# A change to a kernel

A Trainium2 kernel in raw Bass. Each change is traced through the code before it is run; then its result is given, and at the end why.

## The inputs

From the reference program:

~~~python
kernel_name = 'mk_gnn_resnorm_d4_gnn_r32_3bca52'
~~~

The reference program's inputs, by name, type and shape:

~~~text
x: float32 [3125, 128]
src: int32 [100000]
dst: int32 [100000]
edge_attr_16: float32 [100000, 16]
edge_attr_32: float32 [100000, 32]
edge_type_9: int32 [100000]
L0_gnn_Wl1: float32 [128, 128]
L0_gnn_bl1: float32 [128]
L0_gnn_Wr1: float32 [128, 128]
L0_gnn_Wl2: float32 [128, 128]
L0_gnn_bl2: float32 [128]
L0_gnn_Wr2: float32 [128, 128]
L1_gnn_W_msg: float32 [128, 128]
L1_gnn_b_msg: float32 [128]
L1_gnn_edge_embed: float32 [9, 128]
L1_gnn_W_ih: float32 [384, 128]
L1_gnn_W_hh: float32 [384, 128]
L1_gnn_b_ih: float32 [384]
L1_gnn_b_hh: float32 [384]
L2_gnn_vn_emb: float32 [1, 128]
L2_gnn_conv_edge_w: float32 [3, 16, 128]
L2_gnn_conv_edge_b: float32 [3, 128]
L2_gnn_conv_w1: float32 [3, 128, 256]
L2_gnn_conv_b1: float32 [3, 256]
L2_gnn_conv_w2: float32 [3, 256, 128]
L2_gnn_conv_b2: float32 [3, 128]
L2_gnn_bn_gamma: float32 [3, 128]
L2_gnn_bn_beta: float32 [3, 128]
L2_gnn_vn_w1: float32 [2, 128, 256]
L2_gnn_vn_b1: float32 [2, 256]
L2_gnn_vn_g1: float32 [2, 256]
L2_gnn_vn_be1: float32 [2, 256]
L2_gnn_vn_w2: float32 [2, 256, 128]
L2_gnn_vn_b2: float32 [2, 128]
L2_gnn_vn_g2: float32 [2, 128]
L2_gnn_vn_be2: float32 [2, 128]
L3_gnn_Wl0: float32 [128, 128]
L3_gnn_bl0: float32 [128]
L3_gnn_Wr0: float32 [128, 128]
L3_gnn_br0: float32 [128]
L3_gnn_We0: float32 [32, 128]
L3_gnn_att0: float32 [4, 32]
L3_gnn_b0: float32 [128]
L3_gnn_g0: float32 [128]
L3_gnn_be0: float32 [128]
L3_gnn_Wl1: float32 [128, 128]
L3_gnn_bl1: float32 [128]
L3_gnn_Wr1: float32 [128, 128]
L3_gnn_br1: float32 [128]
L3_gnn_We1: float32 [32, 128]
L3_gnn_att1: float32 [4, 32]
L3_gnn_b1: float32 [128]
L3_gnn_g1: float32 [128]
L3_gnn_be1: float32 [128]
L3_gnn_Wl2: float32 [128, 128]
L3_gnn_bl2: float32 [128]
L3_gnn_Wr2: float32 [128, 128]
L3_gnn_br2: float32 [128]
L3_gnn_We2: float32 [32, 128]
L3_gnn_att2: float32 [1, 128]
L3_gnn_b2: float32 [128]
L3_gnn_g2: float32 [128]
L3_gnn_be2: float32 [128]
~~~

## The kernel

This version passes the check below. Parts that the changes do not touch are left out, as marked.

~~~python
import concourse.bass as bass
from concourse import mybir
from contextlib import ExitStack
F32, I32 = mybir.dt.float32, mybir.dt.int32
ALU, ACT, AX = mybir.AluOpType, mybir.ActivationFunctionType, mybir.AxisListType
P = 128
D = 128
N, E = 3125, 100000
TILES = -(-N // P)
NP = TILES * P
CH = 4
GE = CH * P
GROUPS = -(-E // GE)
CHUNKS = GROUPS * CH
EP = GROUPS * GE
STEPS = GROUPS + TILES - 1
RING = 8
PEEL = 12
NSG = STEPS + 4
NSP = STEPS + 12
BF16 = mybir.dt.bfloat16
TYPES = 9
CROWS = GROUPS // 2
BIG = 1e30
EPS = 1e-5
INV = (1.0 + EPS) ** -0.5
COLS = [(a, min(512, NP - a)) for a in range(0, NP, 512)]
DVE_SHARE, ACT_SHARE = 72, 96
AHEAD = 7
assert (STEPS - PEEL) % (2 * RING) == 0 and NSG % (2 * RING) == 0 and CHUNKS % CROWS == 0
VEC_COLS = ["L2_gnn_vn_emb", "L2_gnn_conv_b1", "L2_gnn_conv_b2", "L2_gnn_bn_gamma", "L2_gnn_bn_beta", "L2_gnn_vn_b1",
            "L2_gnn_vn_g1", "L2_gnn_vn_be1", "L2_gnn_vn_b2", "L2_gnn_vn_g2", "L2_gnn_vn_be2", "L1_gnn_b_ih", "L1_gnn_b_hh",
            "L3_gnn_g0", "L3_gnn_be0", "L3_gnn_g1", "L3_gnn_be1"]
VEC_ROWS = (["L0_gnn_bl1", "L0_gnn_bl2", "L3_gnn_g2", "L3_gnn_be2"]
            + [f"L3_gnn_{v}{l}" for l in range(3) for v in ("bl", "br", "att", "b")])
def stages():
    whole = lambda *names: [(*n, False) for n in names]
    pieces = lambda *names: [(*n, True) for n in names]
    def norm(name):
        return pieces(("dve", f"{name} norm stats"), ("act", f"{name} norm root"), ("dve", f"{name} norm out"))
    yield from whole(("pool", "constants"), ("dve", "step tables 1"), ("pe", "sum of tile ends"),
                     ("dve", "step tables 2"))
    yield from pieces(("pe", "transpose x"), ("act", "x transposed"))
    yield from whole(("dve", "step order"))
    for l in (1, 2):
# ... lines 46 to 82 left out
ORDER = list(stages())
ENGINE = {name: engine for engine, name, _ in ORDER}
TURNS = {name: sum(not s[2] for s in ORDER[:k]) for k, (_, name, _) in enumerate(ORDER)}
PIECES = {name: sum(s[2] for s in ORDER[:k]) for k, (_, name, _) in enumerate(ORDER)}
def build(nc, a, out):
    ctx = ExitStack()
    with ctx:
        def sb(name, shape, dt=F32):
            return ctx.enter_context(nc.sbuf_tensor(name, shape, dt))
        def sem(name):
            return ctx.enter_context(nc.semaphore(name))
        res = sb("res", [P, NP])
        ht = sb("ht", [P, NP])
        agg = sb("agg", [P, NSP * 16])
        hr = sb("hr", [P, NP])
        w1 = sb("w1", [P, NP])
        w2 = sb("w2", [P, NP])
        xrb = sb("xrb", [P, TILES * 3 * D], BF16)
        right_parts = xrb[:, :].rearrange("p (t k f) -> p k t f", k=3, f=D)
        xr = xrb[:, :].bitcast(F32)
        cnt = xr[0:TYPES + 1, :]
        rdeg = sb("rdeg", [P, TILES])
        halves = sb("halves", [P, TILES, 6])
        st = sb("st", [P, TILES, 2])
        root, rstd = sb("root", [P, TILES]), sb("rstd", [P, TILES])
        eps = sb("eps", [P, 1])
        rden = sb("rden", [P, TILES, 4])
        mx = sb("mx", [P, TILES * 4])
        ident = sb("ident", [P, P])
        identb = sb("identb", [P, P], BF16)
        iota_d = sb("iota_d", [P, P])
        iota_t = sb("iota_t", [P, TYPES])
        iota_s = sb("iota_s", [P, NSP])
        pcol = sb("pcol", [P, 3])
        ones = sb("ones", [P, P])
        selcnt = sb("selcnt", [TYPES + 1, 1])
        ends, endi, past_g = hr[:, 2000:2000 + GROUPS], hr[0:TILES - 1, 2200:2200 + GROUPS].bitcast(I32), \
            hr[:, 2400:2400 + GROUPS]
        past, gstep = hr[:, 2600:2600 + NSP], hr[:, 2900:2900 + NSP]
        gl = sb("gl", [P, 1])
        tstep = sb("tstep", [P, NSP])
        tile_i = sb("tile_i", [1, NSP], I32)
        group_i = sb("group_i", [1, NSP], I32)
        idx_in = xr[:, 0:3 * CHUNKS].bitcast(I32).rearrange("p (k c) -> p k c", k=3)
        packed = w1[:, 0:GROUPS * 16]
        fields = agg
        fview = fields[:, :].rearrange("p (s f c) -> p s f c", f=4, c=CH)
        src_i = sb("src_i", [P, NSP * CH], I32)
        dloc = sb("dloc", [P, NSP * CH])
        last = sb("last", [P, NSP * CH])
        etype = hr[:, 1024:1024 + NSP * CH]
        src_g = sb("src_g", [P, CHUNKS + 2 * CH], I32)
        taken_g = sb("taken_g", [1, GROUPS])
        taken_i = sb("taken_i", [1, GROUPS], I32)
        need_i = sb("need_i", [1, NSP], I32)
        slot_i = sb("slot_i", [1, NSP], I32)
        RW = CHUNKS // CROWS * P
        rows_i = hr[0:CROWS, 0:RW].bitcast(I32)
        rows_f = w2[0:CROWS, 0:RW]
        pen = w2[0:CROWS, RW:2 * RW]
        Gall = sb("gathered_rows", [P, RING * CH * D])
        G = [Gall[:, i * CH * D:(i + 1) * CH * D] for i in range(RING)]
        OH = [sb(f"OH{i}", [P, CH * P]) for i in range(RING)]
        OHB = [sb(f"OHB{i}", [P, CH * P], BF16) for i in range(2)]
        TOH = [sb(f"TOH{i}", [P, CH, TYPES + 1]) for i in range(2)]
# ... lines 148 to 150 left out
        WT = [hr[:, RING * P + i * CH * 132:RING * P + (i + 1) * CH * 132] for i in range(2)]
# ... lines 152 to 155 left out
        OHTB = [hr[:, 2592 + i * 256:2592 + (i + 1) * 256].bitcast(BF16) for i in range(2)]
        idx8 = [sb(f"idx8{i}", [P, 2 * CH], I32) for i in range(RING)]
# ... lines 158 to 176 left out
        W = {}
# ... lines 178 to 187 left out
        ps = ctx.enter_context(nc.psum_tensor("ps", [P, 4096], F32))
        def bank(i, n=512, p=P):
            return ps[0:p, 512 * i:512 * i + n]
        turned = bank(0, CH * P // 2).bitcast(BF16)
        table = nc.dram_tensor("node_table", (NP, D), F32, kind="Internal").ap()
        pen_rows = nc.dram_tensor("penalty_rows", (GROUPS * 16, P), F32, kind="Internal").ap()
# ... lines 194 to 200 left out
        plink = sem("plink")
# ... lines 202 to 207 left out
        before = dict(rows=0, listed=0, gathered=[0] * RING)
# ... lines 209 to 224 left out
        EDGES = []
        SUM = {p: sems(p, "rows_out") for p in ("sage 1 edges", "sage 2 edges", "gru edges")}
        GIN = [sems(f"gin {l} edges", "projected", "summed", "rectified", rows=1) for l in range(3)]
        GAT = [sems(f"gat {l} edges", "turned", "onehot_t", "projected", "summed", "leaky", "attended", "score",
# ... lines 229 to 232 left out
        ALL = [*SUM.values(), *GIN, *GAT]
        HEADS = [4, 4, 1]
        def begin(eng, name):
            if TURNS[name]:
                eng.wait_ge(turn, TURNS[name])
            if PIECES[name]:
                for p in range(len(COLS)):
                    eng.wait_ge(piece[p], PIECES[name])
        def by_piece(eng, name):
            assert (name, True) in [s[1:] for s in ORDER]
            eng.wait_ge(turn, TURNS[name])
            for p, (c, w) in enumerate(COLS):
                if PIECES[name]:
                    eng.wait_ge(piece[p], PIECES[name])
                yield p, slice(c, c + w), range(c // P, (c + w) // P)
        STORES = 16 * 4
        PASS_TABLES = ("sage 2 edges", "gru edges", *[f"gin {l} edges" for l in range(3)],
                       *[f"gat {l} edges" for l in range(3)])
        IN_TABLE = {name: STORES + 16 * len(COLS) * (k + 1) for k, name in enumerate(PASS_TABLES)}
        block = ctx.enter_context(nc.Block())
        def held(eng, semaphore, value):
            if not (isinstance(value, int) and value < 1):
                eng.wait_ge(semaphore, value)
        def on(s):
            return not isinstance(s, int) or s >= 0
        def walk(eng, body, ahead=0, rounds=1, each_turn=None):
            for s in range(-ahead, PEEL):
                body(s, s % RING)
            span = rounds * RING
            with eng.Fori(0, (STEPS - PEEL) // span) as j:
                if each_turn:
                    each_turn()
                for k in range(PEEL, PEEL + span):
                    body(j * span + k, k % RING)
        def landed(s, u, S, what):
            n, before = (CH, S["gathered before"][u]) if what == "gathered" else (S["rows"], S["rows before"])
            return (s - u) * (16 * n // RING) + (16 * n + before)
        @block.sync
        def _(sp):
            sp.dma_start(src_g[:, 0:CHUNKS], a["src_cols"]).then_inc(lists_in, 16)
            sp.dma_start(endi[:, :], a["dst_ends"].to_broadcast([TILES - 1, GROUPS])).then_inc(lists_in, 16)
            for k, name in enumerate(("dst_cols", "next_cols", "type_cols")):
                sp.dma_start(idx_in[:, k, :], a[name]).then_inc(lists_in, 16)
            sp.dma_start(rows_i[:, :], a["dst_rows"].rearrange("(p k) e -> p (k e)", p=CROWS)).then_inc(lists_in, 16)
            sp.dma_start(res[:, :].rearrange("p (t f) -> p t f", f=D),
                         a["x"].rearrange("(t p) f -> p t f", p=P)).then_inc(loaded, 16)
            for dst, src in loads:
                sp.dma_start(dst, src).then_inc(loaded, 16)
            def store(made, x, dst):
                for p, (c, w) in enumerate(COLS):
                    sp.wait_ge(piece[p], PIECES[made] + 1)
                    t = c // P
                    sp.dma_start(dst[t * P:t * P + w].rearrange("(t p) f -> p t f", p=P),
                                 x[:, c:c + w].rearrange("p (t f) -> p t f", f=D)).then_inc(stored, 16)
            def edge_rows(S, l_at, depth, parts):
                sp.wait_ge(stored, IN_TABLE[l_at])
                def load(s, u):
                    g = sp.value_load(group_i[0:1, bass.ds(s, 1)], min_val=0, max_val=GROUPS - 1)
                    held(sp, S["projected"], s - depth + 1)
                    if "scanned" in S:
                        held(sp, S["scanned"], s - RING + 1)
                    parts(g, u)
# ... lines 295 to 305 left out
            for l in range(3):
                store(f"gin {l} rows out", hr, table)
                def gin_parts(g, u, l=l):
                    sp.dma_start(ea1[u % 4][0:64, :], a["ea16"][bass.ds(g * 64, 64), :]).then_inc(GIN[l]["edge_data"][u], 16)
                edge_rows(GIN[l], f"gin {l} edges", 4, gin_parts)
            for l in range(3):
                store(f"gat {l} left out", hr, table)
                H = HEADS[l]
                def gat_parts(g, u, l=l, H=H):
                    sp.dma_start(ea4[u][:, :], a["ea32"][bass.ds(g * P, P), :]).then_inc(GAT[l]["edge_data"][u], 16)
                    sp.dma_start(pn[u][0:CH * H, :],
                                 pen_rows[bass.ds(g * 16, CH * H), :]).then_inc(GAT[l]["edge_data"][u], 16)
                edge_rows(GAT[l], f"gat {l} edges", RING, gat_parts)
            for p, (c, w) in enumerate(COLS):
# ... lines 320 to 323 left out
                else:
                    assert w == P
                    sp.dma_start(out[c:N], res[0:N - c, c:c + w]).then_inc(stored, 16)
            sp.wait_ge(stored, IN_TABLE["gat 2 edges"] + 16 * len(COLS))
        @block.gpsimd
        def _(pool):
            n = 0
            def link(ins):
                nonlocal n
                n += 1
                ins.then_inc(plink, 1)
                pool.wait_ge(plink, n)
            for m in (ident, ones, selcnt):
                pool.memset(m[:, :], 0.0 if m is not ones else 1.0).then_inc(plink, 1)
                n += 1
            pool.memset(eps[:, :], EPS)
            pool.memset(src_g[:, CHUNKS:CHUNKS + 2 * CH], 0).then_inc(plink, 1)
            n += 1
            for i in range(2):
                pool.memset(TOH[i][:, :, :], 1.0)
            for i in range(4):
                pool.memset(ea1[i][:, :], 1.0)
            pool.wait_ge(plink, n)
            link(pool.affine_select(out=ident[:, :], in_=ident[:, :], compare_op=ALU.not_equal, fill=1.0, base=0,
                                    pattern=[[-1, P]], channel_multiplier=1))
            link(pool.affine_select(out=selcnt[:, :], in_=selcnt[:, :], compare_op=ALU.not_equal, fill=1.0, base=-TYPES,
                                    pattern=[[0, 1]], channel_multiplier=1))
            exact = dict(allow_small_or_imprecise_dtypes=True)
            pool.iota(iota_d[:, :], [[1, P]], base=0, channel_multiplier=0, **exact)
            pool.iota(iota_t[:, :], [[1, TYPES]], base=0, channel_multiplier=0, **exact)
            pool.iota(iota_s[:, :], [[1, NSP]], base=0, channel_multiplier=0, **exact)
            pool.iota(pcol[:, 0:1], [[0, 1]], base=0, channel_multiplier=1, **exact)
            pool.iota(pcol[:, 1:2], [[0, 1]], base=P, channel_multiplier=P, **exact).then_inc(turn, 1)
            def order_fields(s):
                g = pool.value_load(group_i[0:1, bass.ds(s, 1)], min_val=0, max_val=GROUPS - 1)
                pool.tensor_copy(fields[:, bass.ds(s * 16, 16)], packed[:, bass.ds(g * 16, 16)]).then_inc(fcopy, 1)
            for S, name in zip(ALL, EDGES):
                src = a["x"] if name == "sage 1 edges" else table
                attention = "rows before" in S and "turned" in S
                index = src_i if attention else src_g
                if name == "sage 1 edges":
                    pool.wait_ge(lists_in, 16 * n_lists)
                else:
                    pool.wait_ge(stored, IN_TABLE[name])
                def list_rows(k, slot, S=S, index=index):
                    pool.tensor_copy(idx8[slot][:, :], index[:, bass.ds(k * 2 * CH, 2 * CH)]).then_inc(S["listed"], 1)
                def fetch_rows(slot, part, S=S, src=src):
                    for i in range(part * CH, (part + 1) * CH):
                        q = (2 * slot + part) % RING
                        pool.indirect_dma_start(
                            out=G[q][:, (i % CH) * D:(i % CH + 1) * D], out_offset=None, in_=src[:, :],
                            in_offset=bass.IndirectOffsetOnAxis(ap=idx8[slot][:, i:i + 1], axis=0),
                        ).then_inc(S["gathered"][q], 16)
                def fetch_steps(k, slot, S=S, list_rows=list_rows, fetch_rows=fetch_rows):
                    held(pool, S["weighted"], 2 * k + 2 - RING)
                    pool.wait_ge(S["listed"], k + (1 + S["listed before"]))
                    list_rows(k + 1, (slot + 1) % RING)
                    for part in range(2):
                        fetch_rows(slot, part)
                def announce(k, slot, S=S):
                    for part in range(2):
                        q = (2 * slot + part) % RING
                        pool.wait_ge(S["gathered"][q], (k * 2 + (part - q)) * (16 * CH // RING)
                                     + (16 * CH + S["gathered before"][q]))
                    pool.sem_inc(S["landed"], 2)
                def fetch_groups(k, slot, S=S, list_rows=list_rows, fetch_rows=fetch_rows, announce=announce):
                    if not (isinstance(k, int) and k < RING // 2):
                        done = pool.value_load(taken_i[0:1, bass.ds(k * 2 + (1 - RING), 1)], min_val=1, max_val=STEPS)
                        pool.wait_ge(S["summed"] if "summed" in S else S["rows_out"], done)
                        pool.sem_inc(pairs_begun, 1)
                    pool.wait_ge(S["listed"], k + (1 + S["listed before"]))
                    list_rows(k + 1, (slot + 1) % RING)
                    fetch_rows(slot, 0)
                    if not (isinstance(k, int) and k < 1):
                        announce(k - 1, (slot - 1) % RING)
                    fetch_rows(slot, 1)
                pairs, fetch = (NSG // 2, fetch_steps) if attention else (GROUPS // 2, fetch_groups)
                peeled = RING + pairs % RING
# ... lines 402 to 416 left out
        def _(act):
            n = 0
            def stage(name):
                assert ENGINE[name] == "act"
                begin(act, name)
            def pieces(name):
                assert ENGINE[name] == "act"
                return by_piece(act, name)
            def root_of(name):
                for p, _, ts in pieces(name):
                    act.activation(root[:, ts.start:ts.stop], st[:, ts.start:ts.stop, 1], ACT.Sqrt,
                                   bias=eps[:, 0:1]).then_inc(piece[p], 1)
            def out_of_psum(name, dst, func=ACT.Copy, **more):
                for p, cs, _ in pieces(name):
                    if func == ACT.Copy:
                        act.copy(dst[:, cs], ps[:, cs]).then_inc(piece[p], 1)
                    else:
                        act.activation(dst[:, cs], ps[:, cs], func, **more).then_inc(piece[p], 1)
            def order_fields(s):
                g = act.value_load(group_i[0:1, bass.ds(s, 1)], min_val=0, max_val=GROUPS - 1)
                act.copy(fields[:, bass.ds(s * 16, 16)], packed[:, bass.ds(g * 16, 16)]).then_inc(fcopy, 1)
# ... lines 438 to 441 left out
            def copy_rows(name):
                S = SUM[name]
                begin(act, name)
                def body(s, u):
                    need = act.value_load(need_i[0:1, bass.ds(s, 1)], min_val=1, max_val=GROUPS)
                    at = act.value_load(slot_i[0:1, bass.ds(s, 1)], min_val=0, max_val=(RING - 1) * CH * D)
                    held(act, S["scattered"], s - RING + 1)
                    act.wait_ge(S["landed"], need + S["passes before"] * GROUPS)
                    act.copy(rows[u], Gall[:, bass.ds(at, CH * D)]).then_inc(S["rows_out"], 1)
                walk(act, body)
            out_of_psum("x transposed", ht)
            act.wait_ge(stored, STORES)
            for l in (1, 2):
                copy_rows(f"sage {l} edges")
                for p, cs, _ in pieces(f"sage {l} relu"):
                    act.activation(hr[:, cs], w1[:, cs], ACT.Relu).then_inc(piece[p], 1)
                if l == 2:
                    root_of("sage norm root")
# ... lines 460 to 468 left out
            for l in range(3):
                out_of_psum(f"gin {l} rows out", hr)
                S = GIN[l]
                begin(act, f"gin {l} edges")
                def rectify(s, u, S=S):
                    act.wait_ge(S["summed"], s + 1)
                    act.activation(rows[u], rows[u], ACT.Relu).then_inc(S["rectified"], 1)
# ... lines 476 to 492 left out
            for l in range(3):
                H = HEADS[l]
                C = D // H
                S = GAT[l]
# ... lines 497 to 539 left out
        def _(pe):
            def stage(name):
                assert ENGINE[name] == "pe"
                begin(pe, name)
            def pieces(name):
                assert ENGINE[name] == "pe"
                return by_piece(pe, name)
            def transpose_all(name, x):
                for p, _, ts in pieces(name):
                    for t in ts:
                        m = pe.transpose(ps[:, t * P:(t + 1) * P], x[:, t * P:(t + 1) * P], ident[:, :])
                    m.then_inc(piece[p], 1)
            def rows_of(name, xt, w):
                for p, _, ts in pieces(name):
                    for t in ts:
                        m = pe.matmul(ps[:, t * P:(t + 1) * P], xt[:, t * P:(t + 1) * P], w, start=True, stop=True)
                    m.then_inc(piece[p], 1)
            def features_of(name, *terms):
                for p, cs, _ in pieces(name):
                    for k, (w, x) in enumerate(terms):
                        m = pe.matmul(ps[:, cs], w, x[:, cs], start=(k == 0), stop=(k == len(terms) - 1))
                    m.then_inc(piece[p], 1)
            def scatter(s, u, S):
                if not (isinstance(s, int) and s < 2):
                    pe.wait_ge(S["added"], s - 1)
                for c in range(CH):
                    m = pe.matmul(bank(u % 2, P), rows[u][:, c * D:(c + 1) * D], OH[u][:, c * P:(c + 1) * P],
                                  start=(c == 0), stop=(c == CH - 1))
                return m
            stage("sum of tile ends")
            pe.matmul(bank(1, GROUPS, 1), ones[0:TILES - 1, 0:1], past_g[0:TILES - 1, :], start=True, stop=True)
            pe.matmul(bank(0, NSP), ones[0:TILES - 1, :], past[0:TILES - 1, :], start=True, stop=True).then_inc(turn, 1)
            pe.wait_ge(loaded, 16 * n_loads)
            transpose_all("transpose x", res)
            for l in (1, 2):
                S = SUM[f"sage {l} edges"]
                begin(pe, f"sage {l} edges")
                def body(s, u, S=S, l=l):
                    pe.wait_ge(S["rows_out"], s + 1)
                    pe.wait_ge(S["onehot"], s + 1)
                    m = scatter(s, u, S)
                    if l == 1:
                        for c in range(CH):
                            m = pe.matmul(bank(2 + u % 2, P, TYPES + 1), TOH[u % 2][:, c, :],
                                          OH[u][:, c * P:(c + 1) * P], start=(c == 0), stop=(c == CH - 1))
                    m.then_inc(S["scattered"], 1)
# ... lines 586 to 594 left out
            S = SUM["gru edges"]
            begin(pe, "gru edges")
            def body(s, u):
                pe.wait_ge(S["rows_out"], s + 1)
                pe.wait_ge(S["onehot"], s + 1)
                scatter(s, u, S).then_inc(S["scattered"], 1)
# ... lines 601 to 609 left out
            for l in range(3):
                transpose_all(f"gin {l} rows", ht)
                S = GIN[l]
                begin(pe, f"gin {l} edges")
                def project(s, u, S=S, l=l):
                    pe.wait_ge(S["edge_data"][u], landed(s, u, S, "rows"))
                    if not (isinstance(s, int) and s < 2):
                        pe.wait_ge(S["summed"], s - 1)
                    pe.matmul(bank(2 + u % 2), ea1[u % 4][:, :], W["L2_conv_edge"][:, l * CH * D:(l + 1) * CH * D],
                              start=True, stop=True).then_inc(S["projected"], 1)
                project(0, 0)
                def body(s, u, S=S, project=project):
                    project(s + 1, (u + 1) % RING)
                    pe.wait_ge(S["onehot"], s + 1)
                    pe.wait_ge(S["rectified"], s + 1)
                    scatter(s, u, S).then_inc(S["scattered"], 1)
# ... lines 626 to 643 left out
            for l in range(3):
                H = HEADS[l]
                C = D // H
                KH = CH * H
                S = GAT[l]
# ... lines 649 to 655 left out
                def project(s, u, S=S, l=l):
                    t = pe.value_load(tile_i[0:1, bass.ds(s, 1)], min_val=0, max_val=TILES - 1)
                    right = [xrb[:, bass.ds(t * (3 * D) + k * D, D)] for k in range(3)]
                    pe.wait_ge(S["edge_data"][u], landed(s, u, S, "rows"))
                    held(pe, S["summed"], s - 1)
                    pe.matmul(term[u % 2], ea4[u], W[f"L3_gnn_We{l}"][:, :], start=True, stop=False)
                    pe.wait_ge(S["onehot_t"], s + 1)
                    for c in range(CH):
                        for k in range(3):
                            m = pe.matmul(term[u % 2][:, c * D:(c + 1) * D], OHTB[u % 2][:, c * P:(c + 1) * P],
                                          right[k], start=False, stop=(c == CH - 1 and k == 2))
                    m.then_inc(S["projected"], 1)
# ... lines 668 to 708 left out
        def _(dve):
            n = 0
            def link(ins):
                nonlocal n
                n += 1
                ins.then_inc(dlink, 1)
                dve.wait_ge(dlink, n)
            def stage(name):
                assert ENGINE[name] == "dve"
                begin(dve, name)
            def pieces(name):
                assert ENGINE[name] == "dve"
                return by_piece(dve, name)
            def tiled(x):
                return x.rearrange("p (t f) -> p t f", f=D)
            def per_row(name, n):
                return W[name][:, None, :].to_broadcast([P, n, D])
            def row_stats(p, ts, x):
                for t in ts:
                    ins = dve.bn_stats(halves[:, t, :], x[:, t * D:(t + 1) * D])
                link(ins)
                for t in ts:
                    ins = dve.bn_aggr(st[:, t, :], halves[:, t, :])
                ins.then_inc(piece[p], 1)
            def norm_out(name, dst, x):
                for p, _, ts in pieces(name):
                    link(dve.reciprocal(rstd[:, ts.start:ts.stop], root[:, ts.start:ts.stop]))
                    for t in ts:
                        ins = dve.tensor_scalar(dst[:, t * D:(t + 1) * D], x[:, t * D:(t + 1) * D], st[:, t, 0:1],
                                                rstd[:, t:t + 1], ALU.subtract, ALU.mult)
                    ins.then_inc(piece[p], 1)
            def one_hot(s, u, S):
                dve.tensor_tensor(OH[u][:, :].rearrange("p (c d) -> p c d", d=P),
                                  dloc[:, bass.ds(s * CH, CH)][:, :, None].to_broadcast([P, CH, P]),
                                  iota_d[:, None, :].to_broadcast([P, CH, P]), ALU.is_equal).then_inc(S["onehot"], 1)
            def finish(S):
                if "landed" in S:
                    dve.wait_ge(S["landed"], GROUPS * (1 + S["passes before"]))
                for q in range(RING):
                    if "landed" not in S:
                        dve.wait_ge(S["gathered"][q], landed(NSG - RING + q, q, S, "gathered"))
                    if "rows" in S:
                        dve.wait_ge(S["edge_data"][q], landed(NSG - RING + q, q, S, "rows"))
                dve.wait_ge(S["added"], STEPS)
                dve.sem_inc(turn, 1)
            stage("step tables 1")
            dve.wait_ge(lists_in, 16 * n_lists)
            link(dve.tensor_copy(ends[0:TILES - 1, :], endi[:, :]))
            link(dve.tensor_scalar(pcol[:, 2:3], pcol[:, 0:1], float(P - 1), None, ALU.is_equal))
            link(dve.tensor_scalar(ends[0:TILES - 1, :], ends[0:TILES - 1, :], pcol[0:TILES - 1, 1:2], None, ALU.is_lt))
            link(dve.tensor_reduce(gl[0:TILES - 1, :], ends[0:TILES - 1, :], AX.X, ALU.add))
            link(dve.tensor_scalar(past_g[0:TILES - 1, :], iota_s[0:TILES - 1, 0:GROUPS], gl[0:TILES - 1, 0:1], None,
                                   ALU.is_ge))
            link(dve.tensor_tensor(gl[0:TILES - 1, :], gl[0:TILES - 1, :], pcol[0:TILES - 1, 0:1], ALU.add))
            dve.tensor_scalar(past[0:TILES - 1, :], iota_s[0:TILES - 1, :], gl[0:TILES - 1, 0:1], None,
                              ALU.is_gt).then_inc(turn, 1)
            stage("step tables 2")
            link(dve.tensor_copy(tstep[:, :], bank(0, NSP)))
            link(dve.tensor_tensor(gstep[:, :], iota_s[:, :], tstep[:, :], ALU.subtract))
            link(dve.tensor_scalar(gstep[:, :], gstep[:, :], float(GROUPS - 1), None, ALU.min))
            link(dve.tensor_copy(tile_i[0:1, :], tstep[0:1, :]))
            link(dve.tensor_copy(group_i[0:1, :], gstep[0:1, :]))
            link(dve.tensor_scalar(gstep[0:1, :], gstep[0:1, :], 1.0, None, ALU.add))
            link(dve.tensor_copy(need_i[0:1, :], gstep[0:1, :]))
            link(dve.tensor_scalar(slot_i[0:1, :], group_i[0:1, :], RING - 1, (CH * D).bit_length() - 1,
                                   ALU.bitwise_and, ALU.logical_shift_left))
            link(dve.tensor_tensor(taken_g[:, :], bank(1, GROUPS, 1), iota_s[0:1, 0:GROUPS], ALU.add))
            link(dve.tensor_scalar(taken_i[:, :], taken_g[:, :], 1.0, None, ALU.add))
            pk = packed.rearrange("p (g f c) -> p f g c", f=4, c=CH)
            def chunks(x):
                return x.rearrange("p (g c) -> p g c", c=CH)
            dve.tensor_copy(pk[:, 0], chunks(src_g[:, 0:CHUNKS]))
            dve.tensor_copy(pk[:, 1], chunks(idx_in[:, 0, :]))
            dve.tensor_copy(pk[:, 3], chunks(idx_in[:, 2, :]))
            link(dve.tensor_copy(pk[:, 2], chunks(idx_in[:, 1, :])))
            link(dve.tensor_tensor(pk[:, 2], pk[:, 2], pk[:, 1], ALU.not_equal))
            link(dve.tensor_scalar(pk[:, 2], pk[:, 2], pcol[:, 2:3], None, ALU.max))
            dve.tensor_scalar(pk[:, 3], pk[:, 3], 0.0, float(TYPES - 1), ALU.max, ALU.min).then_inc(turn, 1)
            dve.wait_ge(turn, TURNS["step order"])
            def order_fields(s):
                g = dve.value_load(group_i[0:1, bass.ds(s, 1)], min_val=0, max_val=GROUPS - 1)
                dve.tensor_copy(fields[:, bass.ds(s * 16, 16)], packed[:, bass.ds(g * 16, 16)]).then_inc(fcopy, 1)
# ... lines 791 to 793 left out
            link(dve.memset(cnt[:, :], 0.0))
            dve.wait_ge(fcopy, NSP)
            def stepped(x):
                return x[:, :].rearrange("p (s c) -> p s c", c=CH)
# ... lines 798 to 809 left out
            V = {k[7:]: W["col_" + k] for k in VEC_COLS if k[:2] == "L2"}
# ... lines 811 to 826 left out
                def one_hot_all(s, u):
                    if first:
                        dve.tensor_tensor(TOH[u % 2][:, :, 0:TYPES],
                                          etype[:, bass.ds(s * CH, CH)][:, :, None].to_broadcast([P, CH, TYPES]),
                                          iota_t[:, None, :].to_broadcast([P, CH, TYPES]), ALU.is_equal)
                    one_hot(s, u, S)
                one_hot_all(0, 0)
                def body(s, u):
                    one_hot_all(s + 1, (u + 1) % RING)
                    add_sums(s, u, S, first)
                walk(dve, body)
                finish(S)
            def add_sums(s, u, S, first=False):
                t = dve.value_load(tile_i[0:1, bass.ds(s, 1)], min_val=0, max_val=TILES - 1)
                if not (isinstance(s, int) and s < 1):
                    dve.wait_ge(S["added"], s)
                dve.wait_ge(S["scattered"], s + 1)
                w = agg[:, bass.ds(t * P, P)]
                if first:
                    cw = cnt[:, bass.ds(t * P, P)]
                    dve.tensor_tensor(cw, cw, bank(2 + u % 2, P, TYPES + 1), ALU.add)
                dve.tensor_tensor(w, w, bank(u % 2, P), ALU.add).then_inc(S["added"], 1)
# ... lines 849 to 874 left out
            for p, cs, _ in pieces("gru state"):
                link(dve.tensor_tensor(hr[:, cs], ht[:, cs], w1[:, cs], ALU.subtract))
                link(dve.tensor_tensor(hr[:, cs], hr[:, cs], w2[:, cs], ALU.mult))
                dve.tensor_tensor(hr[:, cs], hr[:, cs], w1[:, cs], ALU.add).then_inc(piece[p], 1)
            for p, cs, ts in pieces("gru norm stats"):
                link(dve.tensor_tensor(w1[:, cs], ps[:, cs], res[:, cs], ALU.add))
                row_stats(p, ts, w1)
            norm_out("gru norm out", res, w1)
            for l in range(3):
                S = GIN[l]
# ... lines 885 to 889 left out
                def add_term(s, u, S=S):
                    need = dve.value_load(need_i[0:1, bass.ds(s, 1)], min_val=1, max_val=GROUPS)
                    at = dve.value_load(slot_i[0:1, bass.ds(s, 1)], min_val=0, max_val=(RING - 1) * CH * D)
                    dve.wait_ge(S["landed"], need + S["passes before"] * GROUPS)
                    dve.wait_ge(S["projected"], s + 1)
                    dve.tensor_tensor(rows[u], Gall[:, bass.ds(at, CH * D)], bank(2 + u % 2),
                                      ALU.add).then_inc(S["summed"], 1)
                one_hot(0, 0, S)
                add_term(0, 0)
                def body(s, u, S=S, add_term=add_term):
                    one_hot(s + 1, (u + 1) % RING, S)
                    add_term(s + 1, (u + 1) % RING)
                    add_sums(s, u, S)
                walk(dve, body)
                dve.wait_ge(S["rectified"], STEPS + 1)
                dve.wait_ge(S["added"], STEPS)
                finish(S)
                if l < 2:
# ... lines 908 to 921 left out
            for l in range(3):
                H = HEADS[l]
                C = D // H
                KH = CH * H
                HC = H * (C + 1)
                S = GAT[l]
# ... lines 928 to 946 left out
                def load_tile(s, u):
                    tiles[u] = dve.value_load(tile_i[0:1, bass.ds(s, 1)], min_val=0, max_val=TILES - 1)
                def by_chunk(x, heads_first=False):
                    return x.rearrange("p (h c) -> p c h" if heads_first else "p (c h) -> p c h", c=CH)
                def chunk_max(s, u):
                    so = by_chunk(segout[u % 2][:, 0:CH * (H + 1)])
                    dve.wait_ge(S["seg_out"], s + 1)
                    dve.scalar_tensor_tensor(out=by_chunk(sval[:, 0:KH]), in0=so[:, :, H:H + 1].to_broadcast([P, CH, H]),
                                             scalar=-BIG, in1=so[:, :, 0:H], op0=ALU.add,
                                             op1=ALU.min).then_inc(S["chunk_max"], 1)
                def step_max(s, u):
                    dve.wait_ge(S["chunk_max"], s + 1)
                    dve.tensor_reduce(smx[:, 0:H], sval[:, 0:KH].rearrange("p (c h) -> p h c", c=CH), AX.X,
                                      ALU.max).then_inc(S["step_max"], 1)
                tile_max = {}
                def new_max(s, u):
                    tile_max[0] = mt = mx[:, bass.ds(tiles[u] * 4, H)]
                    held(dve, S["kept"], s)
                    dve.wait_ge(S["step_max"], s + 1)
                    dve.tensor_tensor(mnew[:, 0:H], smx[:, 0:H], mt, ALU.max).then_inc(S["new_max"], 1)
                def max_drop(s, u):
                    dve.wait_ge(S["new_max"], s + 1)
                    dve.tensor_tensor(mdif[u % 2][:, 0:H], tile_max[0], mnew[:, 0:H],
                                      ALU.subtract).then_inc(S["max_drop"], 1)
                def keep_max(s, u):
                    dve.wait_ge(S["max_drop"], s + 1)
                    dve.tensor_scalar(tile_max[0], mnew[:, 0:H], 1.0, None, ALU.mult).then_inc(S["kept"], 1)
                def add_terms(s, u):
                    dve.wait_ge(S["gathered"][u], landed(s, u, S, "gathered"))
                    dve.wait_ge(S["projected"], s + 1)
                    dve.tensor_tensor(msg[u % 2], G[u][:, :], term[u % 2], ALU.add).then_inc(S["summed"], 1)
                def scan(s, u):
                    dve.wait_ge(S["score_t"], s + 1)
                    dve.tensor_tensor_scan(out=scanned[0:KH, :], data0=pn[u][0:KH, :], data1=score_t, initial=-BIG,
                                           op0=ALU.add, op1=ALU.max).then_inc(S["scanned"], 1)
                def leak(s, u):
                    dve.wait_ge(S["summed"], s + 1)
                    dve.scalar_tensor_tensor(out=lk[u % 2], in0=msg[u % 2], scalar=0.2, in1=msg[u % 2], op0=ALU.mult,
                                             op1=ALU.max).then_inc(S["leaky"], 1)
                def attend(s, u):
                    dve.wait_ge(S["leaky"], s + 1)
                    x = lk[u % 2].rearrange("p (c f) -> p c f", f=D)
                    dve.tensor_tensor(x, x, att[:, None, :].to_broadcast([P, CH, D]), ALU.mult).then_inc(S["attended"], 1)
                def sum_scores(s, u):
                    dve.wait_ge(S["attended"], s + 1)
                    dve.tensor_reduce(by_chunk(score[u % 4][:, 0:KH], True),
                                      lk[u % 2].rearrange("p (c h k) -> p c h k", c=CH, h=H), AX.X,
                                      ALU.add).then_inc(S["score"], 1)
                def below_max(s, u):
                    dve.wait_ge(S["max_of_edge"], s + 1)
                    dve.tensor_tensor(by_chunk(delta[:, 0:KH]), by_chunk(score[u % 4][:, 0:KH], True),
                                      by_chunk(max_of_edge), ALU.subtract).then_inc(S["delta"], 1)
                def seg_rhs(s, u):
                    lst = last[:, bass.ds(s * CH, CH)]
                    dve.wait_ge(S["scan_back"], s + 1)
                    dve.tensor_tensor(by_chunk(segrhs[:, 0:CH * (H + 1)]), by_chunk(scan_back, True),
                                      lst[:, :, None].to_broadcast([P, CH, H + 1]), ALU.mult).then_inc(S["seg_rhs"], 1)
                def rescale(s, u):
                    if u not in tiles:
                        load_tile(s, u)
                    tile_sums[0] = w = agg[:, bass.ds(tiles[u] * HC, HC)]
                    held(dve, S["added"], s)
                    dve.wait_ge(S["scale"], s + 1)
                    wh = w.rearrange("p (h c) -> p h c", h=H)
                    dve.tensor_tensor(wh, wh, scl[u % 2][:, 0:H, None].to_broadcast([P, H, C + 1]),
                                      ALU.mult).then_inc(S["rescaled"], 1)
                tile_sums = {}
                def take_sums(s, u):
                    dve.wait_ge(S["rescaled"], s + 1)
                    dve.wait_ge(S["scattered"], s + 1)
                    dve.tensor_tensor(tile_sums[0], tile_sums[0], sums, ALU.add).then_inc(S["added"], 1)
                def weigh(s, u):
                    dve.wait_ge(S["weight"], s + 1)
                    wt = WT[u % 2][:, 0:KH * (C + 1)].rearrange("p (k c) -> p k c", c=C + 1)
                    dve.tensor_tensor(wt[:, :, 0:C], G[u][:, :].rearrange("p (k c) -> p k c", c=C),
                                      wt[:, :, C:C + 1].to_broadcast([P, KH, C]), ALU.mult).then_inc(S["weighted"], 1)
# ... lines 1023 to 1025 left out
                def body(s, u):
                    for work, k in plan:
                        if on(s + k):
                            work(s + k, (u + k) % RING)
# ... lines 1030 to 1033 left out
                for k, more in (("projected", 4), ("turned", 5), ("onehot_t", 5), ("onehot", AHEAD), ("seg_out", 2),
                                ("score_t", 3), ("scan_back", 2)):
                    dve.wait_ge(S[k], STEPS + more)
                finish(S)
                av = agg[:, 0:TILES * HC].rearrange("p (t h c) -> p t h c", h=H, c=C + 1)
# ... lines 1039 to 1051 left out
                link(dve.tensor_tensor(tiled(w1[:, cs]), tiled(w1[:, cs]), per_row("L3_gnn_g2", len(ts)), ALU.mult))
                dve.tensor_tensor(tiled(w1[:, cs]), tiled(w1[:, cs]), per_row("L3_gnn_be2", len(ts)),
                                  ALU.add).then_inc(piece[p], 1)
            for p, cs, ts in pieces("last norm stats"):
                link(dve.tensor_tensor(w1[:, cs], w1[:, cs], res[:, cs], ALU.add))
                row_stats(p, ts, w1)
            norm_out("last norm out", res, w1)
def kernel(**inputs):
    import numpy as np
    import concourse.bacc as bacc
    from concourse.bass_utils import run_bass_kernel_spmd
    inp = {k: np.asarray(v) for k, v in inputs.items()}
    host = {}
    def pad(v, n, fill):
        return np.concatenate([v, np.full((n - len(v),) + v.shape[1:], fill, v.dtype)])
    def columns(v):
        return v.reshape(CHUNKS, P).T
    dst = pad(inp["dst"], EP + 1, 1 << 20)
    host["x"] = pad(inp["x"], NP, 0)
    host["src_cols"] = columns(pad(inp["src"], EP, 0))
    host["dst_cols"] = columns(dst[:EP])
    host["next_cols"] = columns(dst[1:])
    host["type_cols"] = columns(pad(inp["edge_type_9"], EP, 0))
    host["dst_rows"] = dst[:EP].reshape(CHUNKS, P)
    host["dst_ends"] = dst[GE - 1:EP:GE].reshape(1, GROUPS)
    host["ea16"] = pad(inp["edge_attr_16"], EP, 0).reshape(CHUNKS, P, 16).transpose(0, 2, 1).reshape(CHUNKS * 16, P)
    host["ea32"] = pad(inp["edge_attr_32"], EP, 0).reshape(CHUNKS, P, 32).transpose(0, 2, 1).reshape(CHUNKS * 32, P)
    for k in ("L0_gnn_Wl1", "L0_gnn_Wr1", "L0_gnn_Wl2", "L0_gnn_Wr2",
              *[f"L3_gnn_{v}{l}" for l in range(3) for v in ("Wl", "Wr")]):
        host[k] = inp[k]
    def blocks(w):
        b = np.zeros((CH, w.shape[0], CH, D), w.dtype)
        for c in range(CH):
            b[c, :, c] = w
        return b.reshape(-1, CH * D)
    for l in range(3):
        host[f"L3_gnn_We{l}"] = blocks(inp[f"L3_gnn_We{l}"])
    for k in ("L1_gnn_W_msg", "L1_gnn_W_ih", "L1_gnn_W_hh"):
        host[k] = inp[k].T
    host["L1_aug"] = np.concatenate([inp["L1_gnn_edge_embed"], inp["L1_gnn_b_msg"][None]])
    host["L2_conv_edge"] = np.concatenate([np.concatenate([blocks(inp["L2_gnn_conv_edge_w"][l]),
                                                           np.tile(inp["L2_gnn_conv_edge_b"][l], CH)[None]])
                                           for l in range(3)], 1)
    for k in ("L2_gnn_conv_w1", "L2_gnn_vn_w1"):
        host[k] = inp[k].transpose(1, 0, 2).reshape(D, -1)
    for k in ("L2_gnn_conv_w2", "L2_gnn_vn_w2"):
        host[k] = inp[k].reshape(-1, 2, D, D).transpose(2, 0, 1, 3).reshape(D, -1)
    for k in VEC_COLS:
        host["col_" + k] = inp[k].reshape(-1, D).T
    for k in VEC_ROWS:
        host[k] = inp[k].reshape(1, -1)
    nc = bacc.Bacc("TRN2", target_bir_lowering=False, num_devices=1)
    arrays, args = {}, {}
    for name, v in host.items():
        v = np.ascontiguousarray(v)
        arrays[f"in_{name}"] = v
        args[name] = nc.dram_tensor(f"in_{name}", v.shape, mybir.dt.from_np(v.dtype), kind="ExternalInput").ap()
    out = nc.dram_tensor("out", (N, D), F32, kind="ExternalOutput").ap()
# ... lines 1110 to 1113 left out
~~~

## The check

Each version is built for the chip and then run in the instruction-level simulator with its race detector on. The run must end, and the outputs must be finite and agree with the reference within bounds. A version can fail by a data race, a semaphore race, a deadlock, NaN or inf, wrong values, a read of memory that it has not written, or a refusal by the build. The simulator fills memory that was never written with NaN and refuses most reads of bytes that still belong to an earlier tile. The race detector takes semaphore waits and drains, with what follows from them, as order. Queue order serves between TensorE's matmuls and transposes, except in the row-tile case below; on another engine it does not order a compute instruction's write after an earlier compute instruction's read, whatever the distance. It also counts as data races, when nothing orders them, two engines on one PSUM bank and 32-partition quadrant, reads included; two matmuls from different row tiles of one tiling mode into one bank and quadrant; and two Pool instructions in which different Q7 cores both read or both write the same 16 partitions, the cores being counted from each operand's start partition. A wait on an engine's compute instruction covers its earlier compute instructions. Most reads of SBUF or PSUM bytes last written under another tensor's name are refused, padding included.

## Change 1, to the kernel above

~~~diff
--- before.py
+++ after.py
@@ -9,13 +9,14 @@
 TILES = -(-N // P)
 NP = TILES * P
 CH = 4
-GE = CH * P
-GROUPS = -(-E // GE)
+EC = 124
+GE = CH * EC
+GROUPS = 2 * -(-E // (2 * GE)) + 2
 CHUNKS = GROUPS * CH
 EP = GROUPS * GE
 STEPS = GROUPS + TILES - 1
 RING = 8
-PEEL = 12
+PEEL = 20
 NSG = STEPS + 4
 NSP = STEPS + 12
 BF16 = mybir.dt.bfloat16
@@ -27,7 +28,7 @@
 COLS = [(a, min(512, NP - a)) for a in range(0, NP, 512)]
 DVE_SHARE, ACT_SHARE = 72, 96
 AHEAD = 7
-assert (STEPS - PEEL) % (2 * RING) == 0 and NSG % (2 * RING) == 0 and CHUNKS % CROWS == 0
+assert (STEPS - PEEL) % (2 * RING) == 0 and NSG % RING == 0 and CHUNKS % CROWS == 0
 VEC_COLS = ["L2_gnn_vn_emb", "L2_gnn_conv_b1", "L2_gnn_conv_b2", "L2_gnn_bn_gamma", "L2_gnn_bn_beta", "L2_gnn_vn_b1",
             "L2_gnn_vn_g1", "L2_gnn_vn_be1", "L2_gnn_vn_b2", "L2_gnn_vn_g2", "L2_gnn_vn_be2", "L1_gnn_b_ih", "L1_gnn_b_hh",
             "L3_gnn_g0", "L3_gnn_be0", "L3_gnn_g1", "L3_gnn_be1"]
@@ -95,7 +96,7 @@
         ht = sb("ht", [P, NP])
         agg = sb("agg", [P, NSP * 16])
         hr = sb("hr", [P, NP])
-        w1 = sb("w1", [P, NP])
+        w1 = sb("w1", [P, max(NP, GROUPS * 16)])
         w2 = sb("w2", [P, NP])
         xrb = sb("xrb", [P, TILES * 3 * D], BF16)
         right_parts = xrb[:, :].rearrange("p (t k f) -> p k t f", k=3, f=D)
@@ -116,9 +117,9 @@
         pcol = sb("pcol", [P, 3])
         ones = sb("ones", [P, P])
         selcnt = sb("selcnt", [TYPES + 1, 1])
-        ends, endi, past_g = hr[:, 2000:2000 + GROUPS], hr[0:TILES - 1, 2200:2200 + GROUPS].bitcast(I32), \
-            hr[:, 2400:2400 + GROUPS]
-        past, gstep = hr[:, 2600:2600 + NSP], hr[:, 2900:2900 + NSP]
+        ends, endi, past_g = hr[:, 2016:2016 + GROUPS], hr[0:TILES - 1, 2220:2220 + GROUPS].bitcast(I32), \
+            hr[:, 2424:2424 + GROUPS]
+        past, gstep = hr[:, 2628:2628 + NSP], hr[:, 2880:2880 + NSP]
         gl = sb("gl", [P, 1])
         tstep = sb("tstep", [P, NSP])
         tile_i = sb("tile_i", [1, NSP], I32)
@@ -337,6 +338,8 @@
                 pool.memset(m[:, :], 0.0 if m is not ones else 1.0).then_inc(plink, 1)
                 n += 1
             pool.memset(eps[:, :], EPS)
+            pool.memset(Gall[:, :], 0.0).then_inc(plink, 1)
+            n += 1
             pool.memset(src_g[:, CHUNKS:CHUNKS + 2 * CH], 0).then_inc(plink, 1)
             n += 1
             for i in range(2):
@@ -371,8 +374,8 @@
                     for i in range(part * CH, (part + 1) * CH):
                         q = (2 * slot + part) % RING
                         pool.indirect_dma_start(
-                            out=G[q][:, (i % CH) * D:(i % CH + 1) * D], out_offset=None, in_=src[:, :],
-                            in_offset=bass.IndirectOffsetOnAxis(ap=idx8[slot][:, i:i + 1], axis=0),
+                            out=G[q][0:EC, (i % CH) * D:(i % CH + 1) * D], out_offset=None, in_=src[:, :],
+                            in_offset=bass.IndirectOffsetOnAxis(ap=idx8[slot][0:EC, i:i + 1], axis=0),
                         ).then_inc(S["gathered"][q], 16)
                 def fetch_steps(k, slot, S=S, list_rows=list_rows, fetch_rows=fetch_rows):
                     held(pool, S["weighted"], 2 * k + 2 - RING)
@@ -754,7 +757,7 @@
             stage("step tables 1")
             dve.wait_ge(lists_in, 16 * n_lists)
             link(dve.tensor_copy(ends[0:TILES - 1, :], endi[:, :]))
-            link(dve.tensor_scalar(pcol[:, 2:3], pcol[:, 0:1], float(P - 1), None, ALU.is_equal))
+            link(dve.tensor_scalar(pcol[:, 2:3], pcol[:, 0:1], float(EC - 1), None, ALU.is_equal))
             link(dve.tensor_scalar(ends[0:TILES - 1, :], ends[0:TILES - 1, :], pcol[0:TILES - 1, 1:2], None, ALU.is_lt))
             link(dve.tensor_reduce(gl[0:TILES - 1, :], ends[0:TILES - 1, :], AX.X, ALU.add))
             link(dve.tensor_scalar(past_g[0:TILES - 1, :], iota_s[0:TILES - 1, 0:GROUPS], gl[0:TILES - 1, 0:1], None,
@@ -1064,18 +1067,21 @@
     host = {}
     def pad(v, n, fill):
         return np.concatenate([v, np.full((n - len(v),) + v.shape[1:], fill, v.dtype)])
-    def columns(v):
-        return v.reshape(CHUNKS, P).T
+    def lanes(v, fill):
+        v = v.reshape(CHUNKS, EC, *v.shape[1:])
+        return np.concatenate([v, np.full((CHUNKS, P - EC) + v.shape[2:], fill, v.dtype)], 1)
+    def columns(v, fill=0):
+        return lanes(v, fill).T
     dst = pad(inp["dst"], EP + 1, 1 << 20)
     host["x"] = pad(inp["x"], NP, 0)
     host["src_cols"] = columns(pad(inp["src"], EP, 0))
-    host["dst_cols"] = columns(dst[:EP])
-    host["next_cols"] = columns(dst[1:])
+    host["dst_cols"] = columns(dst[:EP], 1 << 20)
+    host["next_cols"] = columns(dst[1:], 1 << 20)
     host["type_cols"] = columns(pad(inp["edge_type_9"], EP, 0))
-    host["dst_rows"] = dst[:EP].reshape(CHUNKS, P)
+    host["dst_rows"] = lanes(dst[:EP], 1 << 20)
     host["dst_ends"] = dst[GE - 1:EP:GE].reshape(1, GROUPS)
-    host["ea16"] = pad(inp["edge_attr_16"], EP, 0).reshape(CHUNKS, P, 16).transpose(0, 2, 1).reshape(CHUNKS * 16, P)
-    host["ea32"] = pad(inp["edge_attr_32"], EP, 0).reshape(CHUNKS, P, 32).transpose(0, 2, 1).reshape(CHUNKS * 32, P)
+    host["ea16"] = lanes(pad(inp["edge_attr_16"], EP, 0), 0).transpose(0, 2, 1).reshape(CHUNKS * 16, P)
+    host["ea32"] = lanes(pad(inp["edge_attr_32"], EP, 0), 0).transpose(0, 2, 1).reshape(CHUNKS * 32, P)
     for k in ("L0_gnn_Wl1", "L0_gnn_Wr1", "L0_gnn_Wl2", "L0_gnn_Wr2",
               *[f"L3_gnn_{v}{l}" for l in range(3) for v in ("Wl", "Wr")]):
         host[k] = inp[k]
~~~

### Trace

1. Hunks in order.
 - Constants: `EC`, `GE`, `GROUPS`, `PEEL`, and through them `CHUNKS`, `EP`, `STEPS`, `NSG`, `NSP`, `CROWS`.
 - The assert now asks `NSG % RING`.
 - `w1` becomes `max(NP, GROUPS * 16)` wide.
 - The scratch views `ends`, `endi`, `past_g`, `past`, `gstep` move inside `hr`.
 - Pool gains a memset of `Gall`, counted on `plink`.
 - The indirect gathers cover partitions 0 to 123 only.
 - `pcol[:, 2:3]` marks lane 123.
 - The host adds `lanes` and pads each chunk of 124 edges to 128 lanes.

2. Constants.
 - Before: GROUPS 196, CHUNKS 784, STEPS 220, NSG 224, NSP 232, CROWS 98.
 - After: GE = 496 and 2*GE = 992. ceil(100000/992) = 101, so GROUPS = 2*101 + 2 = 204, CHUNKS = 816, EP = 101184.
 - STEPS = 204 + 24 = 228, NSG = 232, NSP = 240, CROWS = 102.
 - Assert: (228 - 20) = 208 = 13*16, 232 = 29*8, 816 = 8*102. All three terms hold.
 - `span` is a multiple of 8, so `body(j * span + k, k % RING)` keeps u equal to s modulo 8. The last trip is j = 12, k = 35 (span 16), giving s = 227 and u = 3; 227 mod 8 is 3.

3. Is the weakened assert, with NSG now an odd multiple of 8, harmful to the waits?
 - `finish` waits `landed(NSG - RING + q, q, ...)`: 224*8 + 64 = 1856 above the base for gathered rows.
 - An attention pass has NSG // 2 = 116 pairs, 232 steps, 29 per slot, and 29*64 = 1856. Equal.
 - `peeled = RING + pairs % RING` is 8 + 4 = 12, leaving 104 = 13*8.
 - For groups, pairs = 102 and peeled = 14, leaving 88 = 11*8. A nonzero remainder already occurred (98 pairs, peeled 10), so the form handles one. The loop itself (lines 402 to 416) is left out.
 - The last listing is k + 1 = 116, columns 928 to 935 of `src_i`, which has 960. For groups it is 102, columns 816 to 823 of `src_g`, which has 824, and the Pool memset writes those tail columns.
 - The last `held(pool, S["weighted"], 2 * k + 2 - RING)` has k = 115 and asks for 224, below 228.
 - The `sems` body, which sets the bases, is left out; the step rests on printed counts.

4. `fetch_groups` and the slot tables.
 - At k = 4 it loads `taken_i[1]`; at k = 101 it loads column 195.
 - `taken_i` is past count plus group plus 1, at most 203 + 24 + 1 = 228 = STEPS, so `max_val=STEPS` holds.
 - `need_i` reaches 204 and `slot_i` is (g & 7) << 9, at most 3584.
 - `announce` for k = 50, part 0: group 100, q = 4, wait (100 - 4)*8 + 64 = 832 = 13*64, the thirteenth load of that slot. Right.
 - All 102 pairs add 2 to `landed`, the 204 that `finish` asks for.

5. Step tables.
 - Padding is 1184 edges: groups 202 and 203 are all padding, and group 201 is real up to edge 99999.
 - `dst_ends` takes `dst[495:101184:496]`, 204 values. The end of group 201 is 1 << 20, so `gl` is at most 201.
 - Tile 24 begins at the latest at s = 201 + 23 + 1 = 225 with g = 201. The last step 227 has g = 203. Every real group is visited for its tiles.

6. Views in `hr`, 3200 wide.
 - `rows_i` has RW = 8*128 = 1024, columns 0 to 1023, on 102 partitions.
 - `etype` is 1024 to 1983, `ends` 2016 to 2219, `endi` 2220 to 2423, `past_g` 2424 to 2627, `past` 2628 to 2867, `gstep` 2880 to 3119.
 - No two meet and the end is inside `hr`.
 - `rows_f` and `pen` fill `w2` columns 0 to 2047. `idx_in` needs 2448 of 4800 columns.
 - The matmuls write 204 and 240 fp32 columns, each inside one 512-column bank.

7. Is `packed` in bounds? 204*16 = 3264 exceeds NP = 3200, and `w1` is now 3264 wide. The printed later uses are `w1[:, cs]` slices with ends up to 3200, so the extra 64 columns are not touched. `fields` needs 240*16 = 3840, and `agg` is sized by NSP. The attention use needs 25*132 = 3300.

8. `order_fields` and `fcopy`: DVE waits `fcopy` at NSP = 240. The split uses 72 and 96, which would leave 72 to Pool against 64 before. Those loops are left out. 72 is already the DVE share, so a multiple of 8 appears acceptable, but the unroll is not printed.

9. Do lanes 124 to 127 of `G` hold unwritten bytes?
 - Gathers write `G[q][0:EC, ...]`, while `act.copy(rows[u], Gall[...])`, `add_term`, `add_terms` and `weigh` read all 128 partitions.
 - `pool.memset(Gall[:, :], 0.0).then_inc(plink, 1)` writes all of it, `n += 1` follows, and `pool.wait_ge(plink, n)` comes before any gather.
 - The gathers are issued after that wait, and ACT or DVE wait on `landed` or `gathered`, both of which follow. So memset to gather (write after write) and memset to reader are both ordered.
 - The memset starts at partition 0 like its neighbours, so each core stays on its own lanes. It also raises the count for `eps` before it only in order; no wait is left with a stale n.

10. Gather legality: 124 partitions on both `out` and index. The Trainium skill's DMA page says that SWDGE posts all 16 increments whatever the transfer shape, so 64 per step stays true. `idx8` is filled on 128 lanes and read on 124.

11. Can the pad lanes change a sum?
 - Their `dst` is 1 << 20, so `dloc` matches no column of `iota_d` and `OH` is 0 there.
 - A NaN times 0 would still spoil it. Their rows are 0, the attributes are 0 by `lanes(..., 0)`, and the GIN term is the bias. All finite.
 - In attention, 0 messages give score 0 and a finite weight, and `weigh` multiplies zeros.
 - Type is 0, legal, and its `TOH` row meets a zero one-hot.

12. Segment ends.
 - `last` is `next != dst` or lane 123. For lane 123 `next_cols` holds the next chunk's first `dst`, but the max forces 1.
 - For lanes 124 to 127 both fields are 1 << 20, so `last` is 0.
 - The scan runs along e for each (chunk, head) row with `initial=-BIG`, so each chunk starts afresh. Lanes 124 to 127 come after every real lane, so the scan cannot carry them into a real one.
 - The code that builds `pen` is left out; `dst_rows` has the same [816, 128] layout.

13. Host shapes.
 - `lanes` on [101184, 16] gives (816, 124, 16), and the fill shape (816, 4) + (16,) agrees.
 - Transposed and reshaped it is [13056, 128]. The kernel reads 64 rows at g*64, with 204*64 = 13056. For 32 features, 26112 = 204*128.
 - `dst_rows` splits as p = 102, k = 8. `pen_rows` is 3264 rows = 102*32.

14. Space. Growth per partition: `w1` 256 B, `agg` 512 B, six step rows 192 B, `src_i`, `dloc`, `last` 384 B, `src_g` 128 B, `taken` pair 64 B; 1536 B in all. The total cannot be formed, since the weights and row buffers are in the omitted lines. The growth is small, but room is unconfirmed.

15. Weighing. No printed line yields a fault. The riskiest new access is the full-width read of `Gall` where gathers stop at partition 123, closed by the counted memset ahead of `pool.wait_ge(plink, n)`. Residual doubt is SBUF room first, then the omitted loops that depend on NSP and pair counts. The forecast is a pass.

Verdict before the run: it passes the check (chance of passing: 79 in 100).

### Result

The version passed the check. It also gave the right result on a Trainium2 chip.

## Why change 1 passed

A near version deadlocked:

~~~text
DeadlockException: Deadlock detected!
simulate(): machine quiescent with 7 timeline(s) still parked — deadlock:
  The program has branches, so an instruction said to be still to come may never run.
  Core 0: SP is stuck at I-43190 (FusedRegOps, just before kernel.py:310): gin 0 edges_projected (Sem149) is 227 and must be >= 228. Everything found on this core that adds to it has run; PE I-19250 (Matmult, kernel.py:621) is the last in program order.
[cut]
~~~

From that version to this one:

~~~diff
--- before.py
+++ after.py
@@ -12,12 +12,12 @@
 EC = 124
 GE = CH * EC
-GROUPS = -(-E // GE)
+GROUPS = 2 * -(-E // (2 * GE)) + 2
 CHUNKS = GROUPS * CH
 EP = GROUPS * GE
 STEPS = GROUPS + TILES - 1
 RING = 8
-PEEL = 18
-NSG = STEPS + 14
-NSP = STEPS + 22
+PEEL = 20
+NSG = STEPS + 4
+NSP = STEPS + 12
 BF16 = mybir.dt.bfloat16
 TYPES = 9
@@ -29,5 +29,5 @@
 DVE_SHARE, ACT_SHARE = 72, 96
 AHEAD = 7
-assert (STEPS - PEEL) % (2 * RING) == 0 and NSG % (2 * RING) == 0 and CHUNKS % CROWS == 0
+assert (STEPS - PEEL) % (2 * RING) == 0 and NSG % RING == 0 and CHUNKS % CROWS == 0
 VEC_COLS = ["L2_gnn_vn_emb", "L2_gnn_conv_b1", "L2_gnn_conv_b2", "L2_gnn_bn_gamma", "L2_gnn_bn_beta", "L2_gnn_vn_b1",
             "L2_gnn_vn_g1", "L2_gnn_vn_be1", "L2_gnn_vn_b2", "L2_gnn_vn_g2", "L2_gnn_vn_be2", "L1_gnn_b_ih", "L1_gnn_b_hh",
~~~

The fragile place is the number of edge loads against the number of projections. In `edge_rows`, SP issues the load of step s only after `held(sp, S["projected"], s - depth + 1)`, and the GIN passes use depth 4. PE adds to that semaphore `project(0, 0)` and one `project(s + 1, ...)` per step, STEPS + 1 in all. `finish` waits for edge data through step NSG - 1, so loads appear to run to NSG; their loop is left out. The last load needs NSG - 4, which must not exceed STEPS + 1. This rule comes from the code.

Here NSG = 232 and STEPS = 228: the last load needs 228 and PE supplies 229. The line that keeps it is `NSG = STEPS + 4`. Extra groups make STEPS + 4 a multiple of 8, and the relaxed assert accepts 232, which is 8 modulo 16.

The near version had GROUPS 202, STEPS 226 and `NSG = STEPS + 14` = 240. PE supplies 227; the load of step 231 needs 228, exactly the values printed for "gin 0 edges_projected". Its last load would need 236. The passing kernel before the change had 220 needed against 221.

The new partial gathers are safe because the `Gall` memset, waited on through `plink`, fills lanes 124 to 127 first.

The trace in hindsight. The forecast was right. Steps 3 and 9 carried it, but step 3, asking whether NSG harms the waits, tested `finish` and the `weighted` hold and omitted the printed SP hold on `projected`. That is the hold on which the near version stopped; 228 needed against 229 supplied closes it here.

The trip "j = 12, k = 35 (span 16)" in step 2 needs `rounds=2`, which no printed call passes; a printed default walk ends at j = 25, k = 27, the same step 227. Step 8's split of field copies, the loop after `peeled` in step 3, the penalty code in step 12 and the space total in step 14 rested on left-out lines. The pass and the chip result settle these doubts for this version.

To carry over. When group or step counts of a pipelined kernel change, compare the last prefetch's wait (here NSG - depth) with the total its producer posts (here STEPS + 1), because rounding the prefetch count up can exceed it.
